# A change to a kernel

A Trainium2 kernel in Tile for eight cores. Each change is traced through the code before it is run; then its result is given, and at the end why.

## The inputs

From the reference program:

~~~python
kernel_name = 'mk_seq_postln_d1_jaxref_r4_702da6'
_drawn_inputs = setup_float32
def setup_float32(seed: int=0):
    np.random.seed(seed)
    _w = jnp.asarray
    def _L0_attn_setup():
        import jax, jax.numpy as jnp
        import numpy as np
        B, T, D = (4, 512, 256)
        def ste_sign(x):
            return jax.lax.stop_gradient(jnp.sign(x) - x) + x
        key = jax.random.key(0)
        kx, kq, kk, kv = jax.random.split(key, 4)
        return {'x': jax.random.normal(kx, (B, T, D), dtype=jnp.float32), 'bv_q': jax.random.normal(kq, (D,), dtype=jnp.float32) * 0.02, 'bv_k': jax.random.normal(kk, (D,), dtype=jnp.float32) * 0.02, 'bv_v': jax.random.normal(kv, (D,), dtype=jnp.float32) * 0.02}
    _L0_attn_in = _L0_attn_setup()
    def _L0_ffn_setup():
        import math
        import jax, jax.numpy as jnp
        import numpy as np
        CAPACITY_FACTOR = 1.25
        key = jax.random.key(0)
        ks = jax.random.split(key, 5)
        B, S, H, F, E = (4, 1024, 256, 256, 32)
        scale_in = 1.0 / math.sqrt(H)
        scale_mid = 1.0 / math.sqrt(F)
        return {'x': jax.random.normal(ks[0], (B, S, H), dtype=jnp.float32), 'w_router': jax.random.normal(ks[1], (H, E), dtype=jnp.float32) * scale_in, 'w_gate': jax.random.normal(ks[2], (E, H, F), dtype=jnp.float32) * scale_in, 'w_up': jax.random.normal(ks[3], (E, H, F), dtype=jnp.float32) * scale_in, 'w_down': jax.random.normal(ks[4], (E, F, H), dtype=jnp.float32) * scale_mid}
    _L0_ffn_in = _L0_ffn_setup()
    _d = {'L0_attn_x': _L0_attn_in['x'], 'L0_attn_bv_q': _L0_attn_in['bv_q'], 'L0_attn_bv_k': _L0_attn_in['bv_k'], 'L0_attn_bv_v': _L0_attn_in['bv_v'], 'L0_ffn_w_router': _L0_ffn_in['w_router'], 'L0_ffn_w_gate': _L0_ffn_in['w_gate'], 'L0_ffn_w_up': _L0_ffn_in['w_up'], 'L0_ffn_w_down': _L0_ffn_in['w_down']}
    _x0 = _d['L0_attn_x']
    _d['L0_attn_x'] = jax.random.normal(jax.random.fold_in(jax.random.key(0), 1), (4, 2048, 256), dtype=_x0.dtype)
    del _x0
    return _d
def setup_float32(seed=0):
    import zlib
    import numpy as np
    out = dict(_drawn_inputs(seed))
    spreads = {}
    factors = {}
    for name, (base, spread) in spreads.items():
        noise = np.random.default_rng([zlib.crc32(name.encode()), seed]).standard_normal(out[name].shape)
        drawn = base * np.exp(spread * noise) if base else spread * noise
        out[name] = jnp.asarray(drawn.astype(out[name].dtype))
    for name, factor in factors.items():
        out[name] = (out[name] * factor).astype(out[name].dtype)
    return out
def setup_inputs():
    return {k: jnp.asarray(v).astype(jnp.bfloat16) for k, v in setup_float32(0).items()}
~~~

## The kernel

This version passes the check below.

~~~python
from concourse import mybir
from concourse.libnrt import PhysicalAddress, get_dma_mask_from_physical, logical_to_physical_core_id
import concourse.bass as bass
G = [list(range(8))]
BF = mybir.dt.bfloat16
F16 = mybir.dt.float16
F32 = mybir.dt.float32
I32 = mybir.dt.int32
U32 = mybir.dt.uint32
ALU = mybir.AluOpType
AF = mybir.ActivationFunctionType
ET = mybir.EngineType
AX = mybir.AxisListType
EPS = 1e-5
MAGIC = 1.5 * 2.0**23
TINY = 2.0**-126
W = 52
NX = 9
NS = 512
NG = 2
ARMS = 512
CAP = 320.0
def input_shard_spec():
    return {"L0_attn_x": (("core_a", "core_b"), None, None)}
def kernel(tc, ins, outs):
    nc = tc.nc
    out = outs[0]
    x = ins["L0_attn_x"]
    bvq, bvk, bvv = ins["L0_attn_bv_q"], ins["L0_attn_bv_k"], ins["L0_attn_bv_v"]
    wr_d = ins["L0_ffn_w_router"]
    with (
        tc.sbuf_pool(name="keep", bufs=1) as keep,
        tc.psum_pool(name="ps", bufs=1) as ps,
    ):
        def bank_y(shape, dt, name):
            return ps.tile(shape, dt, name=name, tag="y", bufs=4)
        def bank_s(shape, dt, name):
            return ps.tile(shape, dt, name=name, tag="s", bufs=3)
        def bank_m(shape, dt, name):
            return ps.tile(shape, dt, name=name, tag="m", bufs=1)
        def kt(shape, dt, name):
            return keep.tile(shape, dt, name=name)
        wts = kt([128, 3, 32, 2, 256], BF, "wts")
        hb = kt([128, 8, 256], BF, "hb")
        logit = kt([128, 8, 32], F32, "logit")
        og = kt([128, 8, 2, 32], BF, "og")
        mx = kt([128, 8, 8], F32, "mx")
        mi = kt([128, 8, 8], U32, "mi")
        pk = kt([128, 40], F32, "pk")
        gpk = kt([128, 8, 40], F32, "gpk")
        slot = kt([128, 8], F32, "slot")
        ident = kt([128, 128], BF, "ident")
        identf = kt([16, 16], F32, "identf")
        ones = kt([128, 128], BF, "ones")
        ustr = kt([128, 128], BF, "ustr")
        usib = kt([128, 128], BF, "usib")
        dif = kt([128, 128], F32, "dif")
        maskb = kt([128, 192], BF, "maskb")
        iot8 = kt([128, 8], F32, "iot8")
        iotp = kt([128, 8], F32, "iotp")
        iot8h = kt([128, 8], F32, "iot8h")
        iote = kt([128, 32], F32, "iote")
        ioteu = kt([128, 32], U32, "ioteu")
        pidc = kt([128, 1], F32, "pidc")
        pc = kt([128, 1], F32, "pc")
        bc = kt([128, 1], F32, "bc")
        wcol = kt([128, 1], F32, "wcol")
        wc2 = kt([128, 1], F32, "wc2")
        sp = kt([128, 4], F32, "sp")
        io16 = kt([128, NS], F16, "io16")
        bef = kt([128, 8], F32, "bef")
        same = kt([128, 8], F32, "same")
        odd = kt([128, 8], F32, "odd")
        rsa = kt([128, 8], F32, "rsa")
        nba = kt([128, 8], F32, "nba")
        zero32 = kt([128, 32], F32, "zero32")
        wr = kt([128, 2, 32], BF, "wr")
        cq = kt([128, 2], F32, "cq")
        bvec = kt([128, 2, 2], BF, "bvec")
        early_cm = tc.sbuf_pool(name="early", bufs=1)
        early = early_cm.__enter__()
        xs = early.tile([128, 16, 256], BF, name="xs")
        vv = early.tile([128, 16, 256], BF, name="vv")
        st = early.tile([128, 2, 2048], BF, name="st")
        qt = early.tile([128, 2, 1024], BF, name="qt")
        mval = early.tile([128, 192], F32, name="mval")
        bvb = early.tile([128, 256], BF, name="bvb")
        xq = early.tile([128, 8, 256], BF, name="xq")
        man = tc.manual_schedule(engines={ET.PE, ET.Activation, ET.DVE, ET.Pool})
        man.__enter__()
        nc.scalar.dma_start(out=bvec[:, 0], in_=bvq[:].rearrange("(h p) -> p h", p=128))
        nc.scalar.dma_start(out=bvec[:, 1], in_=bvk[:].rearrange("(h p) -> p h", p=128))
        nc.gpsimd.dma_start(out=bvb[:], in_=bvv[:].rearrange("(o d) -> o d", o=1).to_broadcast([128, 256]))
        nc.vector.memset(ones[:], 1.0)
        warm = kt([128, 1], F32, "warm")
        nc.vector.memset(warm[:], 0.0)
        epsc = kt([128, 1], F32, "epsc")
        nc.vector.memset(epsc[:], EPS / 4)
        nc.sync.dma_start(out=wr[:], in_=wr_d[:].rearrange("(h p) e -> p h e", p=128))
        nc.scalar.activation(warm[:], warm[:], AF.Sigmoid)
        nc.gpsimd.iota(dif[:], pattern=[[1, 128]], base=0, channel_multiplier=-1, allow_small_or_imprecise_dtypes=True)
        nc.vector.tensor_scalar(ident[:], dif[:], 0.0, None, op0=ALU.is_equal)
        def load_x(c):
            nc.sync.dma_start(
                out=xs[:, 4 * c : 4 * c + 4],
                in_=x[0, 512 * c : 512 * c + 512].rearrange("(k p) d -> p k d", p=128),
            )
        for c in range(4):
            load_x(c)
        apar = nc.scalar.partition_id() & 1
        for c in range(2):
            nc.scalar.dma_start(
                out=xq[:, 4 * c : 4 * c + 4],
                in_=x[0].rearrange("(j a two) d -> two a j d", two=2, a=128)[bass.ds(apar, 1)].rearrange("o a j d -> (o a) j d")[:, 4 * c : 4 * c + 4],
            )
        for e4 in range(8):
            for m, nm in enumerate(("L0_ffn_w_gate", "L0_ffn_w_up", "L0_ffn_w_down")):
                nc.sync.dma_start(
                    out=wts[:, m, 4 * e4 : 4 * e4 + 4],
                    in_=ins[nm][4 * e4 : 4 * e4 + 4].rearrange("e (c p) f -> p e c f", p=128),
                )
        wu = bank_m([128, 128], F32, "wu")
        for _ in range(36):
            nc.tensor.matmul(wu[:], ones[:], ones[:], start=True, stop=True)
        ppid = nc.gpsimd.partition_id()
        vpar = nc.vector.partition_id() & 1
        def iota(t, pattern, mult, base=0):
            nc.gpsimd.iota(t, pattern=pattern, base=base, channel_multiplier=mult, allow_small_or_imprecise_dtypes=True)
        def sign_inplace(o, i, eng=nc.vector):
            eng.tensor_scalar(o, i, -TINY, TINY, op0=ALU.max, op1=ALU.min)
            eng.tensor_scalar(o, o, 1.0 / TINY, None, op0=ALU.mult)
        sgs, tps = {}, {}
        def prep_sign(c):
            sgs[c] = early.tile([128, 4, 256], BF, name="sg", bufs=2)
            sign_inplace(sgs[c][:], xs[:, 4 * c : 4 * c + 4])
        def prep_tr(c):
            tps[c] = [bank_s([128, 4, 128], BF, "tp") for _ in range(2)]
            for h in range(2):
                for k in range(4):
                    nc.tensor.transpose(tps[c][h][:, k], sgs[c][:, k, 128 * h : 128 * h + 128], ident[:])
                o = st[:, h, 512 * c : 512 * c + 512]
                i = tps[c][h][:].rearrange("p k t -> p (k t)")
                if h == 0:
                    nc.scalar.copy(o, i)
                else:
                    nc.vector.tensor_copy(o, i)
        def prep_q(c, h):
            o = qt[:, h, 256 * c : 256 * c + 256]
            par = apar if h == 0 and c < 2 else vpar
            i = st[:, h, 512 * c : 512 * c + 512].rearrange("p (i two) -> p two i", two=2)[:, bass.ds(par, 1)].rearrange("p o i -> p (o i)")
            if h == 0 and c < 2:
                nc.scalar.activation(o, i, AF.Copy, scale=cq[:, h : h + 1])
            else:
                nc.vector.tensor_scalar(o, i, cq[:, h : h + 1], None, op0=ALU.mult)
        def prep_v(c):
            for k in range(4):
                nc.gpsimd.tensor_tensor(vv[:, 4 * c + k], xs[:, 4 * c + k], bvb[:], op=ALU.mult)
        iota(iot8[:], [[1, 8]], 0)
        iota(iotp[:], [[0, 4], [1, 2]], 0)
        iota(mval[:], [[2, 192]], -1, base=-128)
        nc.gpsimd.tensor_copy(pidc[:], iot8[:, bass.ds(ppid, 1)])
        nc.gpsimd.tensor_copy(pc[:], iotp[:, bass.ds(ppid, 1)])
        nc.gpsimd.tensor_scalar(mval[:], mval[:], pc[:], 0.0, op0=ALU.add, op1=ALU.is_lt)
        nc.gpsimd.tensor_scalar(maskb[:], mval[:], -30000.0, None, op0=ALU.mult)
        sign_inplace(bvb[:], bvb[:], nc.gpsimd)
        nc.vector.memset(zero32[:], 0.0)
        nc.vector.tensor_scalar(ustr[:], dif[:], 0.0, None, op0=ALU.is_gt)
        nc.vector.tensor_scalar(identf[:], dif[0:16, 0:16], 0.0, None, op0=ALU.is_equal)
        prep_sign(0)
        prep_sign(1)
        sign_inplace(bvec[:], bvec[:])
        nc.vector.tensor_tensor(cq[:], bvec[:, 0], bvec[:, 1], op=ALU.mult)
        prep_tr(0)
        prep_q(0, 1)
        prep_tr(1)
        prep_q(0, 0)
        prep_q(1, 0)
        prep_q(1, 1)
        prep_v(0)
        prep_v(1)
        def consts():
            iota(iote[:], [[1, 32]], 0)
            iota(ioteu[:], [[1, 32]], 0)
            iota(wcol[:], [[1, 1]], 1)
            iota(sp[:], [[128, 4]], 1)
            iota(iot8h[:], [[1, 4], [0, 2]], 0)
            iota(io16[:], [[1, NS]], 0)
            yield
            yield
            yield
            nc.vector.tensor_scalar(wc2[:], wcol[:], -float(W), -float(W + NS), op0=ALU.mult, op1=ALU.add)
            nc.vector.tensor_scalar(bc[:], pidc[:], pc[:], 0.5, op0=ALU.subtract, op1=ALU.mult)
            nc.vector.tensor_scalar(usib[:], dif[:], pc[:], 0.0, op0=ALU.add, op1=ALU.is_gt)
            nc.vector.tensor_scalar(bef[:], iot8h[:], bc[:], None, op0=ALU.is_lt)
            nc.vector.tensor_scalar(same[:], iot8h[:], bc[:], None, op0=ALU.is_equal)
            nc.vector.tensor_scalar(odd[:], iot8[:], pidc[:], None, op0=ALU.not_equal)
            nc.vector.tensor_tensor(same[:], same[:], odd[:], op=ALU.mult)
        def rstd(mv, n, eps, y, nb):
            eng = nc.gpsimd
            v = keep.tile([128, n], F32, name=f"rv{n}", bufs=2)
            t = keep.tile([128, n], F32, name=f"rt{n}", bufs=2)
            nm = keep.tile([128, n], F32, name=f"rm{n}", bufs=2)
            eng.tensor_scalar(v[:], mv[:, :, 1], eps, None, op0=ALU.add)
            eng.tensor_scalar(nm[:], mv[:, :, 0], -1.0, None, op0=ALU.mult)
            eng.tensor_scalar(y.bitcast(I32), v[:].bitcast(I32), -0.5, 1597463007.0, op0=ALU.mult, op1=ALU.add)
            eng.tensor_scalar(v[:], v[:], -0.5, None, op0=ALU.mult)
            for _ in range(2):
                eng.tensor_tensor(t[:], y, y, op=ALU.mult)
                eng.tensor_tensor(t[:], t[:], v[:], op=ALU.mult)
                eng.tensor_scalar(t[:], t[:], 1.5, None, op0=ALU.add)
                eng.tensor_tensor(y, t[:], y, op=ALU.mult)
            eng.tensor_tensor(nb, nm[:], y, op=ALU.mult)
        def stats(src, mv):
            stt = keep.tile([128, 6], F32, name="bst", bufs=4)
            nc.vector.bn_stats(stt[:], src)
            nc.vector.bn_aggr(mv, stt[:])
        yts = {}
        mvs = {}
        ats = {}
        def qk(g, kb):
            base = 4 * g
            j0 = max(kb // 2, base)
            diag = kb // 2 >= base
            at = early.tile([128, 512], BF, name="at", bufs=4)
            n = 128 * (base + 4 - j0)
            q0 = 128 * j0
            sc = bank_s([128, 512], F32, "sc")
            for h in range(2):
                nc.tensor.matmul(
                    sc[:, 0:n], st[:, h, 128 * kb : 128 * kb + 128], qt[:, h, q0 : q0 + n],
                    start=h == 0, stop=(h == 1 and not diag),
                )
            if diag:
                m0 = 64 if kb % 2 == 0 else 0
                nc.tensor.matmul(sc[:, 0:128], ident[:], maskb[:, m0 : m0 + 128], start=False, stop=True)
            nc.scalar.activation(at[:, 0:n], sc[:, 0:n], AF.Sigmoid, scale=0.25)
            ats[g, kb] = at
        def av(g, kb):
            base = 4 * g
            j0 = max(kb // 2, base)
            if kb == 0:
                yts[g] = [bank_y([128, 2, 256], F32, "yacc") for _ in range(2)]
                mvs[g] = keep.tile([128, 4, 2], F32, name="mv1", bufs=2)
            yt, at = yts[g], ats[g, kb]
            for j in range(j0, base + 4):
                y = yt[(j - base) // 2]
                nc.tensor.matmul(
                    y[:, j % 2], at[:, 128 * (j - j0) : 128 * (j - j0) + 128], vv[:, kb],
                    start=kb == 0 and j % 2 == 0, stop=False, skip_group_check=True,
                )
                if kb == 2 * j + 1:
                    nc.tensor.matmul(y[:, j % 2], ident[:], xq[:, j], start=False, stop=True, skip_group_check=True)
            if kb % 4 == 3 and kb // 2 > base:
                stt = [keep.tile([128, 6], F32, name="bst", bufs=4) for _ in range(2)]
                for jj in range(2):
                    nc.vector.bn_stats(stt[jj][:], yt[(kb // 2 - base) // 2][:, jj])
                for jj in range(2):
                    nc.vector.bn_aggr(mvs[g][:, kb // 2 - base - 1 + jj], stt[jj][:])
        ga = kt([128, 8], F32, "ga")
        gate_ = [None]
        pjl = {}
        dl_ = []
        nos, ois, exs, xts, pts, yTs = {}, {}, {}, {}, {}, {}
        hts = {}
        def normal(g, pr):
            yt, mv = yts[g], mvs[g]
            c = slice(4 * g + 2 * pr, 4 * g + 2 * pr + 2)
            rstd(mv[:, 2 * pr : 2 * pr + 2], 2, EPS, rsa[:, c], nba[:, c])
            for _ in range({(0, 0): 14, (0, 1): 10, (1, 0): 8, (1, 1): 6}[g, pr]):
                yield
            for jj in range(2):
                j = 4 * g + 2 * pr + jj
                if g:
                    if jj:
                        yield
                        yield
                    nc.scalar.activation(hb[:, j], yt[pr][:, jj], AF.Identity, scale=rsa[:, j : j + 1], bias=nba[:, j : j + 1])
                else:
                    nc.vector.tensor_scalar(hb[:, j], yt[pr][:, jj], rsa[:, j : j + 1], nba[:, j : j + 1], op0=ALU.mult, op1=ALU.add)
            yield
        def center(g, pr):
            yt, mv = yts[g], mvs[g]
            if pr == 0:
                hts[g] = keep.tile([128, 4, 2, 128], BF, name="ht", bufs=1)
            ht = hts[g]
            ce = keep.tile([128, 2, 256], BF, name="ce", bufs=2)
            if g and pr:
                yield
            for jj in range(2):
                nc.vector.tensor_scalar(ce[:, jj], yt[pr][:, jj], mv[:, 2 * pr + jj, 0:1], None, op0=ALU.subtract)
                if g and pr and jj == 0:
                    yield
            for _ in range(3 if g and pr else 4):
                yield
            tpb = bank_m([128, 2, 2, 128], BF, "tpb")
            for jj in range(2):
                for h in range(2):
                    nc.tensor.transpose(tpb[:, jj, h], ce[:, jj, 128 * h : 128 * h + 128], ident[:])
            nc.vector.tensor_copy(ht[:, 2 * pr : 2 * pr + 2], tpb[:])
            yield
        def route(g):
            base = 4 * g
            js = slice(base, base + 4)
            ht = hts[g]
            for _ in range(1 + g):
                yield
            lg = bank_m([128, 4, 32], F32, "lg")
            for jj in range(4):
                for h in range(2):
                    nc.tensor.matmul(lg[:, jj], ht[:, jj, h], wr[:, h], start=h == 0, stop=h == 1)
            nc.vector.tensor_copy(logit[:, js], lg[:])
            yield
            for j in range(base, base + 4):
                nc.vector.max(mx[:, j], logit[:, j])
            if g:
                yield
            for j in range(base, base + 4):
                nc.vector.max_index(mi[:, j], mx[:, j], logit[:, j])
            if g:
                yield
            ib = ioteu[:].rearrange("p (o e) -> p o e", o=1).to_broadcast([128, 4, 32])
            mb = mi[:, js, 0:1].to_broadcast([128, 4, 32])
            nc.vector.tensor_tensor(og[:, js, 0], ib, mb, op=ALU.is_equal)
            nc.vector.tensor_tensor(og[:, js, 1], ib, mb, op=ALU.is_gt)
            yield
            yield
            rk = bank_m([128, 5, 2, 32], F32, "rk")
            for jj in range(4):
                j = base + jj
                nc.tensor.matmul(rk[:, 4], ones[:], og[:, j], start=jj == 0, stop=jj == 3, skip_group_check=True)
                nc.tensor.matmul(
                    rk[:, 0:4, 0], ones[:], og[:, j : j + 1, 1].to_broadcast([128, 4, 32]), start=False, stop=False, skip_group_check=True
                )
                if jj < 3:
                    nc.tensor.matmul(
                        rk[:, jj + 1 : 4, 0], ones[:], og[:, j : j + 1, 0].to_broadcast([128, 3 - jj, 32]), start=False, stop=False,
                        skip_group_check=True,
                    )
            nc.tensor.matmul(rk[:, 0:4, 0], ustr[:], og[:, js, 0], start=False, stop=True, skip_group_check=True)
            prod = keep.tile([128, 4, 32], F32, name="prod", bufs=2)
            nc.vector.tensor_tensor(prod[:], rk[:, 0:4, 0], og[:, js, 0], op=ALU.mult)
            nos[g] = no = keep.tile([128, 2, 32], F32, name=f"no{g}")
            nc.vector.tensor_copy(no[:], rk[:, 4])
            nc.vector.tensor_reduce(slot[:, js], prod[:], axis=AX.X, op=ALU.add)
            ois[g] = oi = keep.tile([1, 32], I32, name=f"oi{g}")
            nc.vector.tensor_copy(oi[:], no[0:1, 1])
            yield
        def dispatch(g):
            base = 4 * g
            xt = keep.tile([128, 2, NS + W], BF, name=f"xt{g}", tag="xy", bufs=3)
            nc.gpsimd.memset(xt[:, :, NS:], 0.0)
            pjs = []
            for jj in range(4):
                pj = keep.tile([128, NS], BF, name="pj", bufs=8)
                nc.vector.tensor_scalar(pj[:], io16[:], slot[:, base + jj : base + jj + 1], None, op0=ALU.is_equal)
                pjs.append(pj)
                if jj % 2:
                    yield
            if g:
                dl_.append(1)
                yield
                yield
            pjl[g] = pjs
            xp = [bank_y([128, 512], F32, "xp") for _ in range(2)]
            for jj in range(4):
                for h in range(2):
                    nc.tensor.matmul(xp[h][:], hb[:, base + jj, 128 * h : 128 * h + 128], pjs[jj][:], start=jj == 0, stop=jj == 3)
            nc.vector.tensor_copy(xt[:, 0, 0:NS], xp[0][:])
            if g:
                yield
            nc.scalar.copy(xt[:, 1, 0:NS], xp[1][:])
            xts[g] = xt
            yield
        def extras(g):
            no = nos[g]
            def col(name):
                return keep.tile([128, 32], F32, name=name, bufs=2)
            cnt, off = no[:, 0], no[:, 1]
            t0, nx, ei, ee, s0, s1, vvv = (col(n) for n in ("t0", "nx", "ei", "ee", "s0", "s1", "vvv"))
            es = keep.tile([128, 2], F32, name="es", bufs=2)
            nc.vector.tensor_scalar(t0[:], cnt, 1.0 / W, -(W + 1.0) / (2.0 * W), op0=ALU.mult, op1=ALU.add)
            nc.vector.tensor_scalar(t0[:], t0[:], MAGIC, None, op0=ALU.add)
            yield
            nc.vector.tensor_scalar(nx[:], t0[:], MAGIC, 0.0, op0=ALU.subtract, op1=ALU.max)
            nc.vector.tensor_tensor_scan(ei[:], nx[:], zero32[:], 0.0, op0=ALU.add, op1=ALU.add)
            yield
            nc.vector.tensor_tensor(ee[:], ei[:], nx[:], op=ALU.subtract)
            nc.vector.tensor_scalar(s0[:], ee[:], wcol[:], None, op0=ALU.is_le)
            yield
            nc.vector.scalar_tensor_tensor(s1[:], ei[:], wcol[:], s0[:], op0=ALU.is_gt, op1=ALU.mult)
            nc.vector.scalar_tensor_tensor(t0[:], s1[:], 1.0, iote[:], op0=ALU.mult, op1=ALU.mult, accum_out=es[:, 0:1])
            yield
            nc.vector.tensor_tensor(vvv[:], cnt, off, op=ALU.add)
            nc.vector.scalar_tensor_tensor(vvv[:], ee[:], float(W), vvv[:], op0=ALU.mult, op1=ALU.add)
            yield
            nc.vector.scalar_tensor_tensor(t0[:], vvv[:], wc2[:], s1[:], op0=ALU.add, op1=ALU.mult, accum_out=es[:, 1:2])
            nc.vector.tensor_scalar(es[:, 1:2], es[:, 1:2], float(NS), None, op0=ALU.add)
            for _ in range(6 if g else 4):
                yield
            exp_ = bank_m([1, 2, 16], F32, "exp")
            for q in range(2):
                nc.tensor.matmul(exp_[:, q], es[0:16, q : q + 1], identf[:], start=True, stop=True)
            ex = keep.tile([1, 2, 16], I32, name=f"ex{g}")
            nc.vector.tensor_copy(ex[:], exp_[:])
            exs[g] = ex
        def unsort_prep(g):
            base = 4 * g
            js = slice(base, base + 4)
            hl = keep.tile([128, 2, 4], BF, name="hl", bufs=2)
            nc.vector.tensor_copy(hl[:, 0], slot[:, js])
            nc.vector.tensor_tensor(hl[:, 1], slot[:, js], hl[:, 0], op=ALU.subtract)
            yield
            yield
            srow = keep.tile([128, NS], F16, name="srow", bufs=1)
            sr = bank_m([128, 4, 128], F32, "sr")
            for k in range(4):
                for q in range(2):
                    nc.tensor.matmul(
                        sr[:, k], hl[:, q, k : k + 1].to_broadcast([128, 128]), ident[:], start=q == 0, stop=q == 1
                    )
            nc.scalar.copy(srow[:], sr[:].rearrange("p a b -> p (a b)"))
            pt = late.tile([128, 4, NS], BF, name=f"pt{g}")
            for k in range(4):
                nc.gpsimd.tensor_scalar(pt[:, k], srow[:], sp[:, k : k + 1], None, op0=ALU.is_equal)
            pts[g] = pt
        why = "window starts are prefix sums of token counts, at most 512; experts are at most 31"
        def gate_up(xt, pair):
            m = len(pair)
            gp = bank_s([128, 2, 4, W], F32, "gp")
            for s, (w, o) in enumerate(pair):
                for k in range(2):
                    for f in range(4):
                        nc.tensor.matmul(
                            gp[:, s, f], w[:, f // 2, k, (f % 2) * 128 : (f % 2) * 128 + 128],
                            xt[:, k, bass.ds(o, W)], start=k == 0 and f == 0 and s == 0, stop=k == 1 and f == 3 and s == m - 1,
                            skip_group_check=True,
                        )
            sl = keep.tile([128, 2, 2, W], BF, name="sl", bufs=3)
            hm = keep.tile([128, 2, 2, W], BF, name="hm", bufs=3)
            nc.scalar.activation(sl[:, 0:m], gp[:, 0:m, 0:2], AF.Silu)
            nc.vector.tensor_tensor(hm[:, 0:m], sl[:, 0:m], gp[:, 0:m, 2:4], op=ALU.mult)
            return hm
        def down(g, yT, pair, hm):
            yp = bank_y([128, 2, 2, W], F32, "yp")
            for s, (w, o) in enumerate(pair):
                for hh in range(2):
                    for k in range(2):
                        nc.tensor.matmul(
                            yp[:, s, hh], w[:, 2, k, 128 * hh : 128 * hh + 128], hm[:, s, k],
                            start=k == 0, stop=k == 1,
                        )
            for s, (w, o) in enumerate(pair):
                nc.scalar.copy(yT[:, :, bass.ds(o, W)], yp[:, s])
        def ffn(g):
            xt, oi = xts[g], ois[g]
            yTs[g] = yT = keep.tile([128, 2, NS + W], BF, name=f"yT{g}", tag="xy", bufs=3)
            pend = []
            fetched = []
            def step(pair):
                pend.append((pair, gate_up(xt, pair)))
                if len(pend) > 2:
                    p, hm = pend.pop(0)
                    down(g, yT, p, hm)
            ws = [keep.tile([128, 3, 2, 256], BF, name="wx", bufs=NX) for _ in range(NX)]
            def fetch():
                es_ = nc.values_load_multi_w_load_instructions(
                    exs[g][0:1, 0, 0:NX], engines=[ET.SP], min_val=0, max_val=31, skip_runtime_bounds_check_because=why
                )[1]
                for i in range(NX):
                    for m, nm in enumerate(("L0_ffn_w_gate", "L0_ffn_w_up", "L0_ffn_w_down")):
                        nc.sync.dma_start(
                            out=ws[i][:, m], in_=ins[nm][bass.ds(es_[i], 1)].rearrange("o (c p) f -> p (o c) f", p=128)
                        )
            for grp in range(4):
                _, os_ = nc.values_load_multi_w_load_instructions(
                    oi[0:1, 8 * grp : 8 * grp + 8], engines=[ET.PE, ET.Activation], min_val=0, max_val=NS,
                    skip_runtime_bounds_check_because=why,
                )
                for q in range(4):
                    step([(wts[:, :, 8 * grp + 2 * q + i], os_[2 * q + i]) for i in range(2)])
                    if g in exs and not fetched:
                        fetched.append(1)
                        fetch()
                    yield
            assert fetched
            _, os_ = nc.values_load_multi_w_load_instructions(
                exs[g][0:1, 1, 0:NX], engines=[ET.PE, ET.Activation], min_val=0, max_val=NS,
                skip_runtime_bounds_check_because=why,
            )
            for q in range((NX + 1) // 2):
                step([(ws[i], os_[i]) for i in range(2 * q, min(NX, 2 * q + 2))])
                yield
            for p, hm in pend:
                down(g, yT, p, hm)
            yield
        def gates():
            dl = late.tile([128, 8, 32], F32, name="dl")
            nc.gpsimd.tensor_tensor(dl[:], logit[:], mx[:, :, 0:1].to_broadcast([128, 8, 32]), op=ALU.subtract)
            nc.gpsimd.tensor_tensor(dl[:], dl[:], rsa[:].rearrange("p (j o) -> p j o", o=1).to_broadcast([128, 8, 32]), op=ALU.mult)
            while not dl_:
                yield
            nc.scalar.activation(dl[:], dl[:], AF.Exp)
            nc.scalar.activation(warm[:], warm[:], AF.Silu)
            for _ in range(5):
                yield
            zs = late.tile([128, 8], F32, name="zs")
            gate = late.tile([128, 8], F32, name="gate")
            nc.vector.tensor_reduce(zs[:], dl[:], axis=AX.X, op=ALU.add)
            nc.vector.reciprocal(gate[:], zs[:])
            nc.vector.tensor_scalar(gate[:], gate[:], 0.5, None, op0=ALU.mult)
            gate_[0] = gate
            yield
        def exchange():
            nc.vector.tensor_tensor(pk[:, 8:40], nos[0][:, 0], nos[1][:, 0], op=ALU.add)
            nc.vector.tensor_copy(pk[:, 0:8], mi[:, :, 0])
            with tc.collective(replica_groups=G, shared_outs=[gpk[:]], sems=1) as cc:
                (r1,) = cc.sems
                inc = cc.remote_dma_broadcast_einops(gpk[:], pk[:], remote_sem=r1, repeat="R p f -> S p R f")
                cc.wait_inc(r1, inc, acquire=[gpk[:]])
        ohs_ = []
        def others():
            tb = late.tile([128, 32, 8], F32, name="tb", tag="tb")
            cb = late.tile([128, 32], F32, name="cb")
            ts_ = late.tile([128, 8, 8], F32, name="ts")
            sidx = late.tile([128, 8, 1], F32, name="sidx")
            ohs = late.tile([128, 8, 32], BF, name="ohs")
            nc.gpsimd.tensor_tensor(
                ts_[:], gpk[:, :, 0:8].rearrange("p r j -> p j r"), same[:].rearrange("p (o r) -> p o r", o=1).to_broadcast([128, 8, 8]), op=ALU.mult
            )
            nc.gpsimd.tensor_tensor(
                tb[:], gpk[:, :, 8:40].rearrange("p r e -> p e r"), bef[:].rearrange("p (o r) -> p o r", o=1).to_broadcast([128, 32, 8]), op=ALU.mult
            )
            for _ in range(2):
                yield
            nc.vector.tensor_reduce(sidx[:, :, 0], ts_[:], axis=AX.X, op=ALU.add)
            yield
            nc.vector.tensor_tensor(
                ohs[:], iote[:].rearrange("p (o e) -> p o e", o=1).to_broadcast([128, 8, 32]), sidx[:].to_broadcast([128, 8, 32]), op=ALU.is_equal
            )
            yield
            nc.vector.tensor_reduce(cb[:], tb[:], axis=AX.X, op=ALU.add)
            ohs_.extend((ohs, cb))
            yield
        def capacity():
            while len(ohs_) < 2:
                yield
            ohs, cb = ohs_
            yield
            r2 = bank_s([128, 8, 32], F32, "r2")
            nc.tensor.matmul(r2[:], ustr[:], og[:, :, 0], start=True, stop=False, skip_group_check=True)
            nc.tensor.matmul(r2[:], usib[:], ohs[:], start=False, stop=False, skip_group_check=True)
            for j in range(7):
                for q, o_ in enumerate((og[:, j : j + 1, 0], ohs[:, j : j + 1])):
                    nc.tensor.matmul(
                        r2[:, j + 1 :], ones[:], o_.to_broadcast([128, 7 - j, 32]), start=False, stop=(j == 6 and q == 1),
                        skip_group_check=True,
                    )
            pr8 = late.tile([128, 8, 32], F32, name="pr8", tag="tb")
            nc.vector.tensor_tensor(
                pr8[:], r2[:], cb[:].rearrange("p (o e) -> p o e", o=1).to_broadcast([128, 8, 32]), op=ALU.add
            )
            yield
            nc.vector.tensor_tensor(pr8[:], pr8[:], og[:, :, 0], op=ALU.mult)
            yield
            pos = late.tile([128, 8], F32, name="pos")
            nc.vector.tensor_reduce(pos[:], pr8[:], axis=AX.X, op=ALU.add)
            yield
            while gate_[0] is None:
                yield
            gate = gate_[0]
            nc.vector.scalar_tensor_tensor(ga[:], pos[:], CAP, gate[:], op0=ALU.is_lt, op1=ALU.mult)
            gates_done.append(1)
            yield from gate_slots(0)
            yield from gate_slots(1)
        gates_done = []
        gss = {}
        def gate_slots(g):
            pjs = pjl[g]
            js = slice(4 * g, 4 * g + 4)
            gh = late.tile([128, 2, 4], BF, name="gh", bufs=2)
            nc.vector.tensor_copy(gh[:, 0], ga[:, js])
            nc.vector.tensor_tensor(gh[:, 1], ga[:, js], gh[:, 0], op=ALU.subtract)
            yield
            yield
            gp_ = bank_m([128, 4, 2], F32, "gs")
            for k in range(4):
                for t in range(4):
                    nc.tensor.matmul(gp_[:, k], pjs[t][:, 128 * k : 128 * k + 128], gh[:, :, t], start=t == 0, stop=t == 3)
            gs = late.tile([128, 4], F32, name="gs", bufs=2)
            nc.vector.tensor_reduce(gs[:], gp_[:], axis=AX.X, op=ALU.add)
            gss[g] = gs
            yield
        def finish(g):
            base = 4 * g
            while g not in pts or g not in gss or (g and not ffn_done):
                yield
            yT, pt, gs = yTs[g], pts[g], gss[g]
            ys = late.tile([128, 4, 256], BF, name="ys", bufs=1)
            for h2 in range(2):
                tq = bank_m([128, 2, 2, 128], BF, "tq") if h2 == 0 else bank_s([128, 2, 2, 128], BF, "tq")
                for k in range(2):
                    for h in range(2):
                        nc.tensor.transpose(tq[:, k, h], yT[:, h, 128 * (2 * h2 + k) : 128 * (2 * h2 + k) + 128], ident[:])
                for k in range(2):
                    kk = 2 * h2 + k
                    o, i, a = ys[:, kk], tq[:, k].rearrange("p h t -> p (h t)"), gs[:, kk : kk + 1]
                    if h2 == 0:
                        nc.vector.tensor_scalar(o, i, a, None, op0=ALU.mult)
                    else:
                        nc.scalar.activation(o, i, AF.Copy, scale=a)
            if g:
                nc.scalar.activation(warm[:], warm[:], AF.Sqrt)
            yield
            yield
            mv = late.tile([128, 4, 2], F32, name="mv2", bufs=2)
            rs = late.tile([128, 4], F32, name="rs2", bufs=2)
            nb = late.tile([128, 4], F32, name="nb2", bufs=2)
            fin = [keep.tile([128, 2, 256], BF, name=f"fin{g}{pr}") for pr in range(2)]
            def back(zp, t):
                nc.tensor.matmul(zp, ident[:], hb[:, base + t], start=True, stop=False)
                for k in range(4):
                    nc.tensor.matmul(zp, pt[:, k, 128 * t : 128 * t + 128], ys[:, k], start=False, stop=k == 3)
            def stat2(pr, src):
                stt = [keep.tile([128, 6], F32, name="bst", bufs=4) for _ in range(2)]
                for i in range(2):
                    nc.vector.bn_stats(stt[i][:], src[i])
                for i in range(2):
                    nc.vector.bn_aggr(mv[:, 2 * pr + i], stt[i][:])
            if g == 0:
                zk = keep.tile([128, 2, 256], F32, name="zk", tag="ht", bufs=1)
                zs = []
                for pr in range(2):
                    while pr and not (1 in exs and 1 in pts and 1 in gss):
                        yield
                    zb = bank_m([128, 2, 256], F32, "zp")
                    for i in range(2):
                        back(zb[:, i], 2 * pr + i)
                    if pr == 0:
                        nc.scalar.copy(zk[:], zb[:])
                        zb = zk
                    zs += [zb[:, i] for i in range(2)]
                    yield
                    if pr:
                        stat2(0, zs)
                        yield
                        stat2(1, zs[2:])
                rstd(mv, 4, EPS / 4, rs[:], nb[:])
                for _ in range(5):
                    yield
                for t in range(4):
                    nc.scalar.activation(fin[t // 2][:, t % 2], zs[t], AF.Identity, scale=rs[:, t : t + 1], bias=nb[:, t : t + 1])
                    if t % 2:
                        send(t // 2, fin[t // 2])
                        yield
                return
            for pr in range(2):
                c = slice(2 * pr, 2 * pr + 2)
                zs = [bank_y([128, 256], F32, "zp")[:] for _ in range(2)]
                for i in range(2):
                    back(zs[i], 2 * pr + i)
                stat2(pr, zs)
                nc.scalar.activation(rs[:, c], mv[:, c, 1], AF.Sqrt, bias=epsc[:])
                nc.vector.reciprocal(rs[:, c], rs[:, c])
                nc.vector.scalar_tensor_tensor(nb[:, c], mv[:, c, 0], -1.0, rs[:, c], op0=ALU.mult, op1=ALU.mult)
                for i in range(2):
                    t = 2 * pr + i
                    if i:
                        nc.vector.tensor_scalar(fin[pr][:, i], zs[i], rs[:, t : t + 1], nb[:, t : t + 1], op0=ALU.mult, op1=ALU.add)
                    else:
                        nc.scalar.activation(fin[pr][:, i], zs[i], AF.Identity, scale=rs[:, t : t + 1], bias=nb[:, t : t + 1])
                send(2 + pr, fin[pr])
        ffn_done = []
        ags = []
        def send(pc_, fin):
            ag = ags[pc_]
            for arm in tc.SwitchCoreId([ET.Pool], n=ARMS):
                rank, root = arm.logical % 8, arm.logical - arm.logical % 8
                phys = [logical_to_physical_core_id(root + r, arm.node_id_4, trn_type="TRN2") for r in range(8)]
                assert phys[rank] == arm.pa.phys
                if rank == 0:
                    if pc_ == 0:
                        cc.wait_entry_barrier(synchronizes=[a[:] for a in ags])
                    n = sum(bin(get_dma_mask_from_physical(p, phys[0])).count("1") for p in phys[1:])
                    cc.wait_inc(cc.sems[pc_], n, acquire=[ag[:]])
                else:
                    to = PhysicalAddress.from_phys(phys[0])
                    cc.remote_dma(
                        ag[:, rank - 1], fin[:], remote_sem=cc.sems[pc_], pid=to.pnc, routing_id=arm.pa.rid,
                        dma_engine_mask=get_dma_mask_from_physical(phys[rank], phys[0]),
                    )
            for r in range(8):
                nc.sync.dma_start(
                    out=out[r // 2, 512 * pc_ : 512 * pc_ + 512].rearrange("(j a two) d -> two a j d", two=2, a=128)[r % 2],
                    in_=ag[:, r - 1] if r else fin[:],
                )
        def chain(*gens):
            for gen in gens:
                yield from gen
        def call(f, *a):
            f(*a)
            yield
        items = [(0, kb) for kb in range(8)] + [(1, kb) for kb in range(16)]
        later = {1: (prep_sign, 2), 2: (prep_tr, 2), 3: (prep_sign, 3), 4: (prep_tr, 3)}
        def both(*gens):
            gens = list(gens)
            while gens:
                for gen in list(gens):
                    if next(gen, gens) is gens:
                        gens.remove(gen)
                yield
        def after(n, gen):
            for _ in range(n):
                yield
            yield from gen
        active = []
        def advance():
            for gen in list(active):
                if next(gen, active) is active:
                    active.remove(gen)
        for n in range(len(items) + 2):
            if n < len(items):
                qk(*items[n])
            if n >= 2:
                av(*items[n - 2])
                g, kb = items[n - 2]
                if kb == 8 * g + 3:
                    active.append(center(g, 0))
                    active.append(normal(g, 0))
                if kb == 8 * g + 7:
                    active.append(normal(g, 1))
                    if g == 0:
                        active.append(chain(center(0, 1), route(0), both(dispatch(0), extras(0))))
            if n in later:
                f, c = later[n]
                f(c)
                if f is prep_tr:
                    prep_v(c)
                    prep_q(c, 0)
                    prep_q(c, 1)
            if n == 5:
                active.append(consts())
            if n < len(items) + 1:
                advance()
        nc.scalar.activation(warm[:], warm[:], AF.Silu)
        active.append(chain(center(1, 1), route(1), both(gates(), chain(call(exchange), after(2, others())), after(3, dispatch(1)), after(5, extras(1)))))
        early_cm.__exit__(None, None, None)
        late_cm = tc.sbuf_pool(name="late", bufs=1)
        late = late_cm.__enter__()
        for i in range(4):
            ag = late.tile([128, 7, 2, 256], BF, name=f"ag{i}")
            ags.append(ag)
        active.append(capacity())
        active.append(after(3, unsort_prep(0)))
        advance()
        while 0 not in xts:
            advance()
        for n, _ in enumerate(ffn(0)):
            advance()
            if 16 <= n < 20:
                nc.gpsimd.memset(ags[n - 16][:].bitcast(F32), 0.0)
        while 1 not in xts:
            advance()
        ccm = tc.collective(replica_groups=G, shared_outs=[a[:] for a in ags], sems=4)
        cc = ccm.__enter__()
        active.append(chain(finish(0), finish(1)))
        active.append(after(2, unsort_prep(1)))
        for _ in ffn(1):
            advance()
        ffn_done.append(1)
        while active:
            advance()
        ccm.__exit__(None, None, None)
        man.__exit__(None, None, None)
        late_cm.__exit__(None, None, None)
~~~

## The check

Each version is built for the chip and then run in the instruction-level simulator with its race detector on. The run must end, and the outputs must be finite and agree with the reference within bounds. A version can fail by a data race, a semaphore race, a deadlock, NaN or inf, wrong values, a read of memory that it has not written, or a refusal by the build. The simulator fills memory that was never written with NaN and refuses most reads of bytes that still belong to an earlier tile. Tile gives a tile its slot at its first write; tiles of one tag take their slots in the order in which the code first writes them, while other ready work may be reordered; a deadlock over slots is found when the kernel is built.

## Change 1, to the kernel above

~~~diff
--- before.py
+++ after.py
@@ -185,9 +185,8 @@
             iota(sp[:], [[128, 4]], 1)
             iota(iot8h[:], [[1, 4], [0, 2]], 0)
             iota(io16[:], [[1, NS]], 0)
-            yield
-            yield
-            yield
+            for _ in range(11):
+                yield
             nc.vector.tensor_scalar(wc2[:], wcol[:], -float(W), -float(W + NS), op0=ALU.mult, op1=ALU.add)
             nc.vector.tensor_scalar(bc[:], pidc[:], pc[:], 0.5, op0=ALU.subtract, op1=ALU.mult)
             nc.vector.tensor_scalar(usib[:], dif[:], pc[:], 0.0, op0=ALU.add, op1=ALU.is_gt)
@@ -266,7 +265,7 @@
             yt, mv = yts[g], mvs[g]
             c = slice(4 * g + 2 * pr, 4 * g + 2 * pr + 2)
             rstd(mv[:, 2 * pr : 2 * pr + 2], 2, EPS, rsa[:, c], nba[:, c])
-            for _ in range({(0, 0): 14, (0, 1): 10, (1, 0): 8, (1, 1): 6}[g, pr]):
+            for _ in range({(0, 0): 12, (0, 1): 9, (1, 0): 8, (1, 1): 6}[g, pr]):
                 yield
             for jj in range(2):
                 j = 4 * g + 2 * pr + jj
@@ -436,7 +435,7 @@
                             skip_group_check=True,
                         )
             sl = keep.tile([128, 2, 2, W], BF, name="sl", bufs=3)
-            hm = keep.tile([128, 2, 2, W], BF, name="hm", bufs=3)
+            hm = keep.tile([128, 2, 2, W], BF, name="hm", bufs=4)
             nc.scalar.activation(sl[:, 0:m], gp[:, 0:m, 0:2], AF.Silu)
             nc.vector.tensor_tensor(hm[:, 0:m], sl[:, 0:m], gp[:, 0:m, 2:4], op=ALU.mult)
             return hm
@@ -458,7 +457,7 @@
             fetched = []
             def step(pair):
                 pend.append((pair, gate_up(xt, pair)))
-                if len(pend) > 2:
+                if len(pend) > 3:
                     p, hm = pend.pop(0)
                     down(g, yT, p, hm)
             ws = [keep.tile([128, 3, 2, 256], BF, name="wx", bufs=NX) for _ in range(NX)]
@@ -501,7 +500,7 @@
                 yield
             nc.scalar.activation(dl[:], dl[:], AF.Exp)
             nc.scalar.activation(warm[:], warm[:], AF.Silu)
-            for _ in range(5):
+            for _ in range(3):
                 yield
             zs = late.tile([128, 8], F32, name="zs")
             gate = late.tile([128, 8], F32, name="gate")
~~~

### Trace

1. Hunks, in order.
   - `consts()`: three `yield` become `for _ in range(11)`. This moves the DVE writes of `wc2`, `bc`, `usib`, `bef`, `same`, `odd` (pool `keep`).
   - `normal`: counts (0,0) 14→12 and (0,1) 10→9. This moves DVE writes of `hb[:, 0:4]`, which read `yts[0]` (PSUM tag "y", 4 slots) and `rsa`, `nba`.
   - `hm`: `bufs=3`→4, shape [128,2,2,52] BF, 416 bytes per slot.
   - `step`: `len(pend) > 2`→`> 3`. `down` runs one step later and touches `yp` (tag "y"), `yT` and the ACT offset registers.
   - `gates()`: five yields after the two activations become three. This moves `zs`, `gate` and `gate_[0]`.

2. Does any reader of the delayed constants come first? `consts` is appended at n=5 and its first `advance` there emits the iotas, so `iote`, `ioteu`, `wcol`, `sp`, `iot8h` and `io16` do not move. Eleven yields cover n=5 to n=15, so the DVE block is emitted at n=16 (n=8 before). The first reader is `wc2` in `extras(0)`. The chain is appended at n=9: `center(0,1)` yields at n=9 to 12 and at n=13 after `tpb`; `route(0)` yields at n=14, 15, 16, 17 and 18. `extras(0)` therefore starts at n=19, and its `wc2` line comes five yields later, at n=24. That is after n=16, so the dependency is traced in the right direction.

3. The other delayed constants: `same` and `bef` are read in `others`, `usib` in `capacity`, both after the item loop. The block's inputs `dif`, `pidc`, `pc`, `iot8`, `iot8h` and `wcol` are `keep` tiles, written earlier and not reused. Nothing in `early` is involved. Closed.

4. `normal(0,0)` is appended at n=5, with `rstd` on its first advance. The `mv` columns 0 and 1 come from `av(0,3)` in the same n, because `kb % 4 == 3 and kb // 2 > base` holds (1 > 0). Twelve yields put the `hb` writes at n=17 (19 before). `normal(0,1)`, appended at n=9, writes at n=18 (19 before). The reader is `dispatch(0)`, whose `pjs` steps are n=19 and 20 and whose `xp` matmuls are at n=21. Both `hb` writes are traced earlier. Closed.

5. Do the "y" slots still rotate? `yts[0]` holds two slots, `yts[1]` takes two at n=10, and `xp` at n=21 needs those of `yts[0]`. Their last readers are `center(0,0)`, `center(0,1)` at n=9, and the `normal` writes at n=17 and 18. All are emitted on DVE before the `xp` matmuls on PE, and wait on Pool only for `rstd`, emitted at n=5 and n=9. No cycle.

6. The `hm` depth. Step 1: pend 1. Step 3: pend 3. Step 4: `gate_up` writes the fourth `hm`, pend becomes 4, and `down` of pair 1 runs. Step 5: three are pending, and the fifth `hm` takes the slot of pair 1, whose `down` is on PE before step 5's `gate_up`. Four slots are exactly enough; at the last loop step (21) the same relation holds with pair 17. `sl` keeps three slots, since it is read by the very next DVE line. `gp` (tag "s", 3 slots) is likewise released inside `gate_up`. Closed.

7. The end of `ffn(0)` now runs three `down` calls with no yield between, instead of two. What holds "y" slots then? Advances after the item loop are numbered from 1: one stands before `ffn(0)`, so yield n is followed by advance n+2. `center(1,1)` takes 6 advances and `route(1)` 8, so `both` starts at advance 15. `dispatch(1)` starts at 18, appends `dl_` at 20, writes both `xp` at 22 and copies `xp[0]`; `xp[1]` is copied only at 23. Advance 22 follows yield 20, the last extras step, so the three final `down` calls fall exactly between the two copies.

8. That gives `xp0`, `xp1`, `yp`, `yp`, `yp`: five tiles for four slots while `xp1` is still held. The third `yp` needs one released slot. `nc.vector.tensor_copy(xt[:, 0, 0:NS], xp[0][:])` was emitted before these calls, so `xp0` frees its slot; each `yp` is also copied by ACT inside its own `down`. Even in strict rotation the fifth tile takes `xp0`'s slot, not `xp1`'s. ACT's copies of `yp` precede the copy of `xp[1]` and do not depend on it. No deadlock, though a fourth pending pair there would be tight under rotation.

9. Tag "xy", 3 slots: first writes in order are `xt0` (memset n=19), `yT0` (first `down`, now step 4), `xt1` (memset at advance 18), `yT1` (step 4 of `ffn(1)`, in `xt0`'s slot). All reads of `xt0` are in `ffn(0)`. The order is kept. Overlapping windows in `yT` are still written in ascending expert order, extras last, because `pend.pop(0)` is FIFO and the tail loop is in order. `finish(0)` is appended after the generator has run dry, and `finish(1)` waits for `ffn_done`, set after the tail.

10. Weights and registers. The extra weights `wx` of `ffn(0)` are read by PE before the fetch of `ffn(1)` is emitted, so the nine slots turn over as dependencies. ACT offsets stay alive one pair longer: six old plus nine new at the extras load, 15 against 13. How many registers an engine offers, the Trainium skill does not say; the growth is two values.

11. `gates`: `dl_` is set at advance 20 by `dispatch`, which runs after `gates` inside `both`, so Exp is emitted at 21. Three yields put `gate` at 24 (26 before). `capacity` sees `ohs_` at 22, builds `r2` at 23, and reaches the gate test at 26. `gate_[0]` was ready there before too, since the chain runs earlier in `active`. `capacity`, `gate_slots` and the single "m" bank thus keep their order. `zs` reads `dl` after Exp in traced order. The long-held `zb` in `finish(0)` remains guarded by `1 in exs and 1 in pts and 1 in gss`.

12. Space: near the limit? Counted per partition with 32-byte rounding, fixed `keep` tiles make 110,560 (`wts` 98,304). The rest of `keep`: rstd temporaries, `bst` and `mv1` 576; `ht` and `ce` 4,096; `prod`, `no`, `oi` 1,792; `xy` 6,816; `pj` 8,192; `extras` and `ex` 2,112; `hl` and `srow` 1,088; `sl` 1,248; `hm` 1,664; `wx` 27,648; `fin` 4,096. This totals 169,888. `early` adds 42,240, giving 212,128. `late` adds about 42,304 (`ag` 28,672, `pt` 8,192, the rest 5,440), giving about 212,192. The Trainium skill's SBUF page puts usable space at about 208 KiB, 212,992 bytes. Some 800 bytes remain after the added 416, so the sum closes narrowly.

13. Weighing: no value changes, and each moved write keeps its place ahead of its readers. The riskiest new accesses are the third tail `yp` beside a live `xp1`, closed by the earlier copy of `xp[0]`, and the added `hm` slot, closed by the sum in step 12. The residual doubt is that narrow space margin. The forecast is a pass.

Verdict before the run: it passes the check (chance of passing: 90 in 100).

### Result

The version passed the check.

## Why change 1 passed

A near version deadlocked:

~~~text
concourse.bass_interp.DeadlockException: Deadlock detected!
Tile xp_680 (needed by I-682, InstMatmult from kernel.py::367) is waiting for a slot of tag 'y' of pool 'ps' (bufs=4); all of that tag's slots are held by yacc_313, yacc_314, yacc_494, yacc_495.
If the tiles on a line above must be live at the same time, raise bufs= for their tag or give some of them another tag.
Core 0, ins I-683, InstMatmult from kernel.py::367 deadlocked waiting for instruction I-682, InstMatmult from kernel.py::367 to start in instruction I-683
Core 0, ins I-684, InstMatmult from kernel.py::367 deadlocked waiting for instruction I-683, InstMatmult from kernel.py::367 to start in instruction I-684
[cut]
~~~

From that version to this one:

~~~diff
--- before.py
+++ after.py
@@ -186,7 +186,6 @@
             iota(iot8h[:], [[1, 4], [0, 2]], 0)
             iota(io16[:], [[1, NS]], 0)
-            yield
-            yield
-            yield
+            for _ in range(11):
+                yield
             nc.vector.tensor_scalar(wc2[:], wcol[:], -float(W), -float(W + NS), op0=ALU.mult, op1=ALU.add)
             nc.vector.tensor_scalar(bc[:], pidc[:], pc[:], 0.5, op0=ALU.subtract, op1=ALU.mult)
@@ -267,5 +266,5 @@
             c = slice(4 * g + 2 * pr, 4 * g + 2 * pr + 2)
             rstd(mv[:, 2 * pr : 2 * pr + 2], 2, EPS, rsa[:, c], nba[:, c])
-            for _ in range({(0, 0): 18, (0, 1): 13, (1, 0): 8, (1, 1): 6}[g, pr]):
+            for _ in range({(0, 0): 12, (0, 1): 9, (1, 0): 8, (1, 1): 6}[g, pr]):
                 yield
             for jj in range(2):
@@ -502,5 +501,5 @@
             nc.scalar.activation(dl[:], dl[:], AF.Exp)
             nc.scalar.activation(warm[:], warm[:], AF.Silu)
-            for _ in range(5):
+            for _ in range(3):
                 yield
             zs = late.tile([128, 8], F32, name="zs")
~~~

The closest risk is tag "y". Four accumulators fill its four slots, and `xp = [bank_y([128, 512], F32, "xp") for _ in range(2)]` in `dispatch(0)` needs those of `yts[0]`. These come free only after the last read, the `nc.vector.tensor_scalar(hb[:, j], yt[pr][:, jj], ...)` of `normal`.

Here `{(0, 0): 12, (0, 1): 9, ...}` starts `normal(0,0)` at n=5 and writes at n=17; `normal(0,1)` starts at n=9 and writes at n=18. `xp` comes at n=21.

In the near version, 18 and 13 put these reads at n=23 and n=22. The message has `xp_680` waiting while `yacc_313`, `yacc_314`, `yacc_494` and `yacc_495` hold every slot. The DVE side is cut from it. Likely DVE stood at `nc.vector.tensor_copy(xt[:, 0, 0:NS], xp[0][:])`, waiting for PE, with the releasing `normal` lines behind it.

The rule comes from the message and from the code's `tc.manual_schedule`: a tile's last readers must not stand on their engine behind a line that waits, directly or through another engine, for its slot. By the code, the near version would also read `hb` at n=21, before writing it at n=22 and n=23; the printed message does not show this. The starting kernel's 14 and 10 both give n=19, still before 21.

On a chip. No chip run of this version is shown, and a pass in the simulator leaves that open.

The trace in hindsight. The forecast was right. Steps 4 and 5 decided it: `hb` written at n=17 and n=18, `xp` at n=21, and the release of `yts[0]` placed on DVE ahead of the `xp` matmuls. The near version's message concerns exactly those slots, although step 13 ranked the third tail `yp` and the added `hm` slot as riskier. Steps 6 to 8 recount well: 21 steps, and three tail `down` calls between advances 22 and 23. Step 12's total of 212,192 bytes against about 208 KiB also recounts. The result settles the doubts over the narrow space margin and the 15 live offsets, since the version was built; step 10 had rested on an unstated register limit.

To carry over. When yields before a PSUM reader in a manually scheduled kernel are changed, count the trip at which the tile's last reader is issued and the trip at which the tile that needs its slot is first written; the reader must come first where it would otherwise stand on its engine behind a line that waits for that tile.
